# A change to a kernel

A Trainium2 kernel in raw Bass. Each change is traced through the code before it is run; then its result is given, and at the end why.

## The inputs

From the reference program:

~~~python
kernel_name = 'mk_perceiver_d2_seqx_r4_5b85a5'
~~~

The reference program's inputs, by name, type and shape:

~~~text
x: float32 [64, 64, 256]
ctx_1024: float32 [64, 256, 256]
mask_BxS2_ik0: int32 [64, 256]
L0_xattn_Wq: float32 [256, 256]
L0_xattn_bq: float32 [256]
L0_xattn_Wk: float32 [256, 256]
L0_xattn_bk: float32 [256]
L0_xattn_Wv: float32 [256, 256]
L0_xattn_bv: float32 [256]
L0_xattn_Wo: float32 [256, 256]
L0_xattn_bo: float32 [256]
L0_attn_context: float32 [2, 512, 192]
L0_attn_Wq: float32 [256, 1024]
L0_attn_Wk: float32 [192, 1024]
L0_attn_Wv: float32 [192, 1024]
L0_attn_Wout: float32 [1024, 256]
L0_attn_bout: float32 [256]
L0_ffn_ew: float32 [6, 3]
L0_ffn_act_w: float32 [6]
L0_ffn_We: float32 [20, 256, 256]
L0_ffn_be: float32 [20, 256]
L0_ffn_Wq: float32 [6, 256, 256]
L0_ffn_Wk: float32 [6, 256, 256]
L0_ffn_Wv: float32 [6, 256, 256]
L0_ffn_Wo: float32 [6, 256, 256]
L0_ffn_ln_g: float32 [256]
L0_ffn_ln_b: float32 [256]
L1_attn_A: float32 [16]
L1_attn_W_b: float32 [16, 256]
L1_attn_b_b: float32 [16]
L1_attn_W_c: float32 [256, 16]
L1_attn_b_c: float32 [256]
L1_attn_D: float32 [256]
L1_attn_W_t: float32 [1, 256]
L1_attn_b_t: float32 [1]
L1_attn_W_o: float32 [256, 256]
L1_attn_b_o: float32 [256]
L1_ffn_W_fc: float32 [1024, 256]
L1_ffn_b_fc: float32 [1024]
L1_ffn_A_fc: float32 [16, 256]
L1_ffn_B_fc: float32 [1024, 16]
L1_ffn_W_proj: float32 [256, 1024]
L1_ffn_b_proj: float32 [256]
L1_ffn_A_proj: float32 [16, 1024]
L1_ffn_B_proj: float32 [256, 16]
~~~

## The kernel

This version passes the check below. Parts that the changes do not touch are left out, as marked.

~~~python
from contextlib import ExitStack
import concourse.bass as bass
from concourse import mybir
F32 = mybir.dt.float32
I32 = mybir.dt.int32
ALU = mybir.AluOpType
ACT = mybir.ActivationFunctionType
AX = mybir.AxisListType
RMAX = bass.bass_isa.ReduceOp.max
P = 128
B, S, D = 64, 64, 256
TOK = B * S
CTX = 256
# ... lines 14 to 19 left out
NODES, PREV = 6, 5
# ... lines 21 to 39 left out
    def sem(self, name):
        self.sems.append(self.nc.alloc_semaphore(f"{self.stage}_{name}"))
        return self.sems[-1]
# ... lines 43 to 64 left out
class BlockNorm:
    def __init__(self, mem, const, bank_pair, name="", eps="eps"):
# ... lines 67 to 81 left out
    def vector_stats(self, dve, n, x):
        for s in range(SUB):
            ins = dve.bn_stats(self.stats[:, s, :], x[:, s, :])
        ins.then_inc(self.stats_ready, 1)
        dve.wait_ge(self.stats_ready, n + 1)
        dve.memset(self.cell[:, :], 0.0)
        for s in range(SUB):
            ins = dve.bn_aggr(self.mean_var[:, s, :], self.stats[:, s, :])
        ins.then_inc(self.var_ready, 1)
    def gpsimd_rstd(self, pool, n):
        pool.wait_ge(self.var_ready, n + 1)
        pool.tensor_tensor(self.var_eps[:, :], self.mean_var[:, :, 1], self.eps[:, 0:SUB], ALU.add).then_inc(self.eps_added, 1)
        pool.wait_ge(self.eps_added, n + 1)
        pool.tensor_tensor(self.rstd[:, :], self.var_eps[:, :], self.mhalf[:, 0:SUB], ALU.pow).then_inc(self.rstd_ready, 1)
    def vector_apply(self, dve, n, x, has_last, xn=None):
# ... lines 97 to 100 left out
        for s in range(SUB):
            ins = dve.tensor_scalar(xn[:, s, :], x[:, s, :], self.mean_var[:, s, 0:1], self.rstd[:, s:s + 1],
                                    ALU.subtract, ALU.mult)
        ins.then_inc(self.xn_ready, 1)
# ... lines 105 to 126 left out
class FfnWeights:
# ... lines 128 to 130 left out
    HI, LO = 0, 1
# ... lines 132 to 244 left out
    def vector_straight_through(self, dve, m):
        src, q = self.flat(self.w[self.NAMES[m]]), self.flat(self.wq[self.NAMES[m]])
        dve.wait_ge(self.quant_step, (m + 1) * 4 + 1)
        dve.tensor_tensor(q, q, src, ALU.subtract).then_inc(self.rest_found, 1)
# ... lines 249 to 295 left out
    def gpsimd_lo(self, pool, first, end):
        for n in range(first, end):
            out, _, _, split = self.products[n]
            pool.wait_ge(self.w_hi, n + 1)
            pool.tensor_tensor(split[self.LO], out, split[self.HI].bitcast(F32), ALU.subtract).then_inc(self.w_lo, 1)
# ... lines 301 to 352 left out
def stage_masked_attention(nc, mem, const, front, x_in, ctx_in, mask_in, W_turned, b_columns, b_o):
# ... lines 354 to 360 left out
    ROW, ROWS = 4, 2 * DIM
# ... lines 362 to 364 left out
    HI, LO = 0, 1
# ... lines 366 to 444 left out
    Q, K, V, O = range(4)
# ... lines 446 to 485 left out
    def _(pool):
# ... lines 487 to 498 left out
        def normalise(u, k):
# ... lines 500 to 502 left out
            pool.tensor_tensor(xn[:, :], x_of(u), mean_var[:, 0:1].to_broadcast([P, D]), ALU.subtract).then_inc(centred, 1)
# ... lines 504 to 685 left out
    def _(act):
# ... lines 687 to 699 left out
        def copy_q(v_):
# ... lines 701 to 703 left out
            for oh in range(DH):
                ins = act.activation(qT[:, HI, oh].rearrange("p b q -> p (b q)"), ring[1][:, oh * P:(oh + 1) * P], ACT.Identity, bias=bias[:, Q, oh:oh + 1])
            ins.then_inc(q_hi, 1)
# ... lines 707 to 712 left out
        def exp(u, t):
            b, s = t // PER_BATCH, t % PER_BATCH
            act.wait_ge(min_found, u * STEPS + t + 1)
            for i in range(2):
                p = s * 2 + i
                ins = act.activation(prob[:, b, p, :], prob[:, b, p, :], ACT.Exp, bias=row_min[:, b, p:p + 1], scale=-1.0,
                                     accum_out=row_sum[:, b, p:p + 1])
            ins.then_inc(exp_done, 1)
# ... lines 721 to 767 left out
    def _(dve):
# ... lines 769 to 779 left out
        def find_min(u, k, t):
# ... lines 781 to 789 left out
            for i in range(2):
                p = s * 2 + i
                ins = dve.tensor_tensor_reduce(prob[:, b, p, :], score[p % ROW][:, p // ROW * CTX:(p // ROW + 1) * CTX],
                                               shut[:, k, b, :], 1.0, 3.4e38, ALU.add, ALU.min,
                                               row_min[:, b, p:p + 1])
            ins.then_inc(min_found, 1)
# ... lines 796 to 800 left out
        def low(dst, src, hi):
            return dve.tensor_tensor(dst, src, hi.bitcast(F32), ALU.subtract)
        def low_biased(dst, src, b, hi):
            return dve.scalar_tensor_tensor(dst, src, b, hi.bitcast(F32), ALU.add, ALU.subtract)
        def q_lo(v_):
            dve.wait_ge(q_hi, v_ + 1)
            for oh in range(DH):
                lo, hi = (qT[:, part, oh].rearrange("p b q -> p (b q)") for part in (LO, HI))
                ins = low_biased(lo, ring[1][:, oh * P:(oh + 1) * P], bias[:, Q, oh:oh + 1], hi)
            ins.then_inc(q_copied, 1)
# ... lines 811 to 813 left out
        def ctx_lo(v_, k):
            dve.wait_ge(ctx_hi, v_ + 1)
            low(ctxT[:, LO].rearrange("p h c -> p (h c)"), ctx_sb[:, k].rearrange("p h c -> p (h c)"),
# ... lines 817 to 831 left out
        def finish(u, k):
            dve.wait_ge(bias_added, u + 1)
            dve.wait_ge(y_mm, u + 2)
            dve.tensor_tensor(x_of(u), ring[0][:, 0:D], x_of(u), ALU.add).then_inc(y_ready, 1)
        def body(u, k, first, last):
# ... lines 837 to 863 left out
            if not first:
                finish(u - 1, 1 - k)
# ... lines 866 to 882 left out
        low(w_kv[:, :, LO].rearrange(merge), wT[:, K:V + 1].rearrange(merge), w_kv[:, :, HI].rearrange(merge)).then_inc(w_lo, 1)
# ... lines 884 to 902 left out
        finish(UNITS - 1, 1)
def stage_wide_attention(nc, mem, const, front, x_out):
# ... lines 905 to 913 left out
    HI, LO = 0, 1
# ... lines 915 to 1033 left out
    def _(sp):
# ... lines 1035 to 1042 left out
        def unit(pair, par, n, u_par, edge):
# ... lines 1044 to 1050 left out
            if h == HEADS - 1 and n >= 2:
                store(n - 2)
        def store(n):
            sp.wait_ge(y_added, n * 2 + ((HEADS - 1) * NBLK + 1) * 2)
            sp.dma_start(block_rows(x_out[n * BLK:(n + 1) * BLK, :]), x_all[:, n * SUB:(n + 1) * SUB, :]).then_inc(y_stored, 16)
# ... lines 1056 to 1058 left out
        for n in (NBLK - 2, NBLK - 1):
            store(n)
        sp.wait_ge(y_stored, 16 * NBLK)
    @block.gpsimd
    def _(pool):
# ... lines 1064 to 1079 left out
        def take_rest(u, s):
# ... lines 1081 to 1085 left out
            pool.tensor_tensor(parts[:, s % 2, LO, :], prob[:, s % 2, :], parts[:, s % 2, HI, :], ALU.subtract).then_inc(part_lo, 1)
# ... lines 1087 to 1230 left out
    def _(act):
# ... lines 1232 to 1239 left out
        def normalise(n):
# ... lines 1241 to 1243 left out
            for s in range(SUB):
                at = n * SUB + s
                ins = act.activation(xn_of(n)[:, s, :], x_all[:, at, :], ACT.Identity, bias=shift[:, at:at + 1], scale=rstd[:, at:at + 1])
            ins.then_inc(xn_ready, 1)
# ... lines 1248 to 1322 left out
    def _(dve):
        def low(dst, src, hi):
            return dve.tensor_tensor(dst, src, hi.bitcast(F32), ALU.subtract)
        def weights_lo(count, par):
            dve.wait_ge(w_hi, count)
            low(w_qo_split[:, par, LO, :], w_qo[:, par, :], w_qo_split[:, par, HI, :]).then_inc(w_lo, 1)
        def kv_lo_part(par, i, bank, count):
            dve.wait_ge(kv_hi, count)
            dve.scalar_tensor_tensor(kv_dst(par, i, LO), bank, down[:, K_AT if i < 2 else V_AT], kv_dst(par, i, HI), ALU.mult, ALU.subtract)\
                .then_inc(kv_lo, 1)
        def query_lo(u, u_par):
            dve.wait_ge(q_hi, u + 1)
            dve.scalar_tensor_tensor(qT[:, u_par, LO, :], query_ps[:, :], down[:, Q_AT], qT[:, u_par, HI, :], ALU.mult, ALU.subtract).then_inc(q_lo, 1)
        def output_lo(half, hf):
            dve.wait_ge(o_hi, half + 1)
            dve.scalar_tensor_tensor(oT[:, hf, LO, :], pv_banks[hf][:, :], v_up, oT[:, hf, HI, :].bitcast(F32), ALU.mult, ALU.subtract)\
                .then_inc(o_lo, 1)
        def add_output(half, hf, n, u_par):
            dve.wait_ge(y_ready, half + 1)
            for s in range(hf * 2, hf * 2 + 2):
                x = x_all[:, rows(n * SUB + s, 1), :].rearrange("p s d -> p (s d)")
                ins = dve.scalar_tensor_tensor(x, misc_ps[:, s % 2 * D:(s % 2 + 1) * D], inv_sum[:, u_par, s:s + 1], x, ALU.mult, ALU.add)
            ins.then_inc(y_added, 1)
# ... lines 1346 to 1387 left out
        def turned_lo(n, t, bank):
            dve.wait_ge(xn_hi, n * DH + t + 1)
            block = slice(n * BLK, (n + 1) * BLK)
            low(xnT[:, LO, t, block], bank[:, :], xnT[:, HI, t, block]).then_inc(xn_lo, 1)
        def stats_of(n):
            for s in range(n * SUB, (n + 1) * SUB):
                ins = dve.bn_stats(stats[:, s, :], x_all[:, s, :])
            ins.then_inc(stats_ready, 1)
            dve.wait_ge(stats_ready, n + 1)
            for s in range(n * SUB, (n + 1) * SUB):
                ins = dve.bn_aggr(mean_var[:, s, :], stats[:, s, :])
            ins.then_inc(var_ready, 1)
# ... lines 1400 to 1439 left out
def stage_cell(nc, mem, const, x_in, ew, act_w, W_pairs, W_own, b_columns, ln_g, ln_b, x_out):
    HEADS = 8
    DIM = D // HEADS
    ROW = HEADS // DH
# ... lines 1444 to 1450 left out
    HI, LO = 0, 1
    PASSES = ((HI, HI), (HI, LO), (LO, HI))
    F32R = mybir.dt.float32r
    MAT = DH * D
    EDGE_AT, OUT_AT, FUSED_AT, SET = 0, MAT, 2 * MAT, 5 * MAT
# ... lines 1456 to 1459 left out
    norm = BlockNorm(mem, const, None)
    last_norm = BlockNorm(mem, const, None, name="last_", eps="eps_cell")
    set_dram = nc.dram_tensor("cell_weights", (NODES, P, 3 * MAT), F32, kind="Internal").ap()
    w_stage = mem.sb("w_stage", [P, SET])
    stage_cell = mem.sb("stage_cell", [P, 1])
    w_set = mem.sb("w_set", [P, 2, SET], F32R)
    ew_sb = mem.sb("ew", [P, NODES * 3])
    act_sb = mem.sb("act_w", [P, NODES])
    be = mem.sb("be", [P, DH, EDGES])
# ... lines 1469 to 1473 left out
    x_ln = mem.sb("x_ln", [P, SUB, D])
    xn = mem.sb("xn", [P, 2, SUB, D])
    x_res = mem.sb("x_res", [P, 2, SUB, D])
    qT = mem.sb("qT", [P, DH, BLK])
    kT = mem.sb("kT", [P, DH, BLK])
    v = mem.sb("v", [P, 2, SUB, 2, P])
    prob = mem.sb("prob", [P, 2, ROW, BLK])
    row_max = mem.sb("row_max", [P, ROW, GROUPS])
    row_sum = mem.sb("row_sum", [P, ROW, GROUPS])
    inv_sum = mem.sb("inv_sum", [P, ROW, GROUPS])
    probT = mem.sb("probT", [P, ROW, BLK])
    oT = mem.sb("oT", [P, 2, DH, BLK], F32R)
    z = mem.sb("z", [P, SUB, D])
    odd_fused = x_res[:, :, :, :].rearrange("p x s d -> p (x s d)")[:, 0:3 * MAT]
    w_loaded = mem.sem("w_loaded")
    rows_loaded = mem.sem("rows_loaded")
    raw_loaded = [mem.sem(f"raw_loaded{i}") for i in range(8)]
    fused_ready = mem.sem("fused_ready")
    fused_done = mem.sem("fused_done")
    staged = mem.sem("staged")
    stage_stored = [mem.sem(f"stage_stored{i}") for i in range(2)]
    set_loaded = mem.sem("set_loaded")
    set_hi = mem.sem("set_hi")
    set_lo = mem.sem("set_lo")
    biases_done = mem.sem("biases_done")
    input_hi = mem.sem("input_hi")
    attended = mem.sem("attended")
    attended_hi = mem.sem("attended_hi")
    attended_lo = mem.sem("attended_lo")
    node_hi = mem.sem("node_hi")
    acc_ready = mem.sem("acc_ready")
    acc_copied = mem.sem("acc_copied")
    proj_ready = mem.sem("proj_ready")
    proj_copied = mem.sem("proj_copied")
    x_loaded = mem.sem("x_loaded")
    res_loaded = [mem.sem(f"res_loaded{i}") for i in range(2)]
    ring_ready = mem.sem("ring_ready")
    ring_copied = mem.sem("ring_copied")
    score_ready = mem.sem("score_ready")
    max_found = mem.sem("max_found")
    subtracted = mem.sem("subtracted")
    exp_done = mem.sem("exp_done")
    summed = mem.sem("summed")
    inv_ready = mem.sem("inv_ready")
    prob_ready = mem.sem("prob_ready")
    res_ready = mem.sem("res_ready")
    z_step = mem.sem("z_step")
# ... lines 1521 to 1534 left out
    def made_of(c):
        return w_stage[:, FUSED_AT:SET] if c % 2 == 0 else odd_fused
    def weight(part, at, ih, cols):
        return w_set[:, part, at + ih * D + cols.start:at + ih * D + cols.stop]
    def half(h):
        return slice(h * P, (h + 1) * P)
    def fused_at(f):
        return FUSED_AT + f * MAT
    def set_number(i, c):
        return i * NODES + c + 1
# ... lines 1545 to 1555 left out
    def output_at(X, final):
        return EARLY_AT if final and X == 1 else Q_AT
# ... lines 1558 to 1573 left out
    def _(sp):
# ... lines 1575 to 1591 left out
            sp.wait_ge(fused_ready, n - RAW + 1)
            load_pair(n)
            if (n - RAW) % 3 == 2:
                store_set((n - RAW) // 3)
        for c in range((PAIRS - RAW) // 3, NODES):
            store_set(c)
        sp.wait_ge(norm.xn_ready, 1)
        sp.dma_start(x_ln[:, :, :], block_rows(x_in[BLK:2 * BLK, :])).then_inc(x_loaded, 16)
        def body(i, last):
            for X in range(2):
                if not isinstance(i, int) or i >= 1:
                    sp.wait_ge(y_stored[X], i * 16)
                elif X == 0:
                    sp.wait_ge(stage_stored[1], STORED)
                sp.dma_start(x_res[:, X], block_rows(x_in[rows((i * 2 + X) * BLK, BLK), :])).then_inc(res_loaded[X], 16)
            if not last:
                for X in range(2):
                    sp.wait_ge(norm.xn_ready, (i + 1) * 2 + X)
                    sp.dma_start(x_ln[:, :, :], block_rows(x_in[rows(((i + 1) * 2 + X) * BLK, BLK), :])).then_inc(x_loaded, 16)
        rounds(sp, body)
    @block.gpsimd
# ... lines 1613 to 1622 stand in the diff
    @block.tensor
    def _(pe):
        pe.wait_ge(w_loaded, 16 * W_LOADS)
        for n in range(PAIRS):
            e = edge[n // 3][n % 3]
            pe.wait_ge(raw_loaded[n % RAW], 16 * (n // RAW + 1))
            for oh in range(DH):
                at = n * DH + oh
                for mh in range(DH):
                    mm = pe.matmul(bias_bank[:, at:at + 1], raw(n, RAW_W)[:, mh, oh * P:(oh + 1) * P], be[:, mh, e:e + 1],
                                   start=(mh == 0), stop=(mh == DH - 1))
            if n >= ROW:
                pe.wait_ge(fused_done, n - ROW + 1)
            for ih in range(DH):
                for mh in range(DH):
                    mm = pe.matmul(score[n % ROW][:, ih * D:(ih + 1) * D], raw(n, RAW_EDGE)[:, mh, ih * P:(ih + 1) * P],
                                   raw(n, RAW_W)[:, mh, :], start=(mh == 0), stop=(mh == DH - 1))
            mm.then_inc(fused_ready, 1)
        pe.wait_ge(fused_done, 3 * NODES)
        pe.wait_ge(biases_done, 1)
        def ring_bank(use, n):
# ... lines 1644 to 1646 left out
        def turn_input(blk, X, banks=score):
            pe.wait_ge(norm.xn_ready, blk + 1)
# ... lines 1649 to 1661 left out
        def project_k(c, X, halves=range(DH)):
# ... lines 1663 to 1687 left out
                            mm = pe.matmul(score[r][b * S:(b + 1) * S, s * P + hf * S:s * P + (hf + 1) * S],
                                           qT[r * DIM:(r + 1) * DIM, hf, tok], kT[r * DIM:(r + 1) * DIM, hf, tok],
                                           start=True, stop=True)
                            if s == SUB - 1 and b == 1 and hf == DH - 1:
                                mm.then_inc(score_ready, 1)
        def turn_early(use, a, X):
            for r in range(EARLY):
                pe.wait_ge(prob_ready, a * ROW + r + 1)
                dst = ring_bank(use + r, r)
                for s in range(SUB):
                    mm = pe.transpose(dst[:, s * P:(s + 1) * P], prob[:, X, r, s * P:(s + 1) * P], ident[:, :])
                mm.then_inc(ring_ready, 1)
        def turn_late(use, a, X):
            for r in range(EARLY, ROW):
                pe.wait_ge(prob_ready, a * ROW + r + 1)
                dst = ring_bank(use + LATE_AT + r - EARLY, r)
                for s in range(SUB):
                    mm = pe.transpose(dst[:, s * P:(s + 1) * P], prob[:, X, r, s * P:(s + 1) * P], ident[:, :])
                mm.then_inc(ring_ready, 1)
        def add_edge(oh, a, c, X, set_no, use):
            if oh == 0:
                if not isinstance(a, int) or a >= 1:
                    pe.wait_ge(acc_copied, a * DH)
                if X == 0:
                    pe.wait_ge(set_lo, set_no * 2 + 1)
            src = node[:, X, :, place(source[c][0])]
            for j, (a_, b_) in enumerate(PASSES):
                for ih in range(DH):
                    if oh == DH - 1 and j == 2 and ih == DH - 1:
                        pe.wait_ge(ring_copied, use + LATE_AT + ROW - EARLY)
                    pe.matmul(acc[oh][:, :], weight(a_, EDGE_AT, ih, half(oh)), src[:, b_, ih, :],
                              start=(j == 0 and ih == 0), stop=False)
        def attend(X):
            for s in range(SUB):
                for b in range(2):
                    tok = slice(s * P + b * S, s * P + (b + 1) * S)
                    for hf in range(DH):
                        keys = slice(hf * S, (hf + 1) * S)
                        for r in range(ROW):
                            mm = pe.matmul(ring[hf][r * DIM:(r + 1) * DIM, tok], v[keys, X, s, b, r * DIM:(r + 1) * DIM],
                                           probT[keys, r, tok], start=True, stop=True)
                        if s == SUB - 1 and b == 1:
                            mm.then_inc(attended, 1)
        def add_output(a):
            for ih in range(DH):
                pe.wait_ge(attended_lo, a * DH + ih + 1)
                for oh in range(DH):
                    for j, (a_, b_) in enumerate(PASSES):
                        mm = pe.matmul(acc[oh][:, :], weight(a_, OUT_AT, ih, half(oh)), oT[:, b_, ih, :], start=False,
                                       stop=(ih == DH - 1 and j == 2))
                    if ih == DH - 1:
                        mm.then_inc(acc_ready, 1)
        def turn_output(use, n):
            for pair in range(SUB // 2):
                dst = ring_bank(use + pair, n + pair)
                for s in range(2):
                    for h in range(DH):
                        mm = pe.transpose(dst[:, s * D + h * P:s * D + (h + 1) * P],
                                          last_node[:, h, (2 * pair + s) * P:(2 * pair + s + 1) * P], ident[:, :])
                mm.then_inc(ring_ready, 1)
        turn_input(0, 0)
        pe.wait_ge(set_lo, 2)
        pe.wait_ge(proj_copied, DH)
        project_v(0, 0)
        project_k(0, 0)
        project_q(0, 0, 0, 0)
        turn_input(1, 1, acc)
        scores(0, 6)
        pe.wait_ge(proj_copied, 6 + DH)
        project_q(DH, 0, 0, 1)
        scores_free(1, DH)
        project_k(0, 1)
        scores_free(1)
        project_v(0, 1)
        scores(DH, 2 * 6)
        turn_early(2 * DH, 0, 0)
        def body(i, last):
            for c, X in slots():
                a = attention(i, c, X)
                final = last and c == NODES - 1
                use = ring_end_at(i, X) if final else ring_at(i, c, X)
                set_no = set_number(i, c)
                add_edge(0, a, c, X, set_no, use)
                turn_late(use, a, X)
                add_edge(1, a, c, X, set_no, use)
                attend(X)
                if final:
                    add_output(a)
                    if X == 0:
                        turn_early(use + EARLY_AT, a + 1, 1)
                    pe.wait_ge(acc_copied, (a + 1) * DH)
                    turn_output(use + output_at(X, final), 0)
                elif c < NODES - 1:
                    scores_free(a + 2, DH)
                    if X == 0:
                        pe.wait_ge(set_lo, set_no * 2 + 2)
                    behind = source[c + 1][2] == c
                    project_k(c + 1, X, range(1) if behind else range(DH))
                    add_output(a)
                    turn_early(use + EARLY_AT, a + 1, 1 - X)
                    if behind:
                        project_k(c + 1, X, range(1, DH))
                        pe.wait_ge(acc_copied, (a + 1) * DH)
                    scores_free(a + 2)
                    project_v(c + 1, X)
                    if source[c + 1][2] != c:
                        pe.wait_ge(acc_copied, (a + 1) * DH)
                    project_q(use + Q_AT, Q_AT, c + 1, X)
                    scores(use + Q_AT, proj_at(i, c, X) + PROJ_SLOT)
                else:
                    scores_free(a + 2, DH)
                    turn_input((i + 1) * 2 + X, X)
                    add_output(a)
                    turn_early(use + EARLY_AT, a + 1, 1 - X)
                    pe.wait_ge(acc_copied, (a + 1) * DH)
                    turn_output(use + Q_AT, 0)
                    scores_free(a + 2)
                    if X == 0:
                        pe.wait_ge(set_lo, set_no * 2 + 2)
                    pe.wait_ge(proj_copied, proj_at(i, c, X) + DH)
                    project_v(0, X)
                    project_k(0, X)
                    project_q(use + Q_AT + DH, Q_AT + DH, 0, X)
                    scores(use + Q_AT + DH, proj_at(i, c, X) + PROJ_LAST)
        rounds(pe, body)
    @block.scalar
    def _(act):
        def load_own(c):
            act.dma_start(w_stage[:, 0:FUSED_AT], W_own[c]).then_inc(set_loaded, 16)
        load_own(0)
        act.wait_ge(staged, 1)
        act.activation(w_set[:, HI, FUSED_AT:SET], w_stage[:, FUSED_AT:SET], ACT.Copy).then_inc(set_hi, 2)
        act.wait_ge(biases_done, 1)
        def load_set(c):
            load_own(c)
            act.dma_start(w_stage[:, FUSED_AT:SET], set_dram[c]).then_inc(set_loaded, 16)
        def split_own(number, c):
            act.wait_ge(set_loaded, 16 if isinstance(number, int) and number == 1 else number * 32)
            for at, factor in ((EDGE_AT, ew_sb[:, 3 * c:3 * c + 1]), (OUT_AT, act_sb[:, c:c + 1])):
                ins = act.activation(w_set[:, HI, at:at + MAT], w_stage[:, at:at + MAT], ACT.Copy, scale=factor)
            ins.then_inc(set_hi, 1)
        def split_fused(number):
            act.activation(w_set[:, HI, FUSED_AT:SET], w_stage[:, FUSED_AT:SET], ACT.Copy).then_inc(set_hi, 1)
        def copy_input(proj, X, banks=score):
# ... lines 1832 to 1842 left out
        def copy_v(proj, X):
            for pair in range(SUB // 2):
                src = score[2 + pair][:, :].rearrange("p (s d) -> p s d", s=2)
                act.wait_ge(proj_ready, proj + pair + 1)
                for hf in range(DH):
                    for b in range(2):
                        ins = act.activation(v[hf * S:(hf + 1) * S, X, 2 * pair:2 * pair + 2, b, :],
                                             src[b * S:(b + 1) * S, :, hf * P:(hf + 1) * P], ACT.Copy)
                ins.then_inc(proj_copied, 1)
# ... lines 1852 to 1862 left out
        act.dma_start(w_stage[:, FUSED_AT:SET], set_dram[0]).then_inc(set_loaded, 16)
# ... lines 1864 to 1869 left out
            for r in range(EARLY):
                act.wait_ge(ring_ready, use + r + 1)
                act.activation(probT[:, r, :], ring[r % 2][:, :], ACT.Copy).then_inc(ring_copied, 1)
        copy_early(2 * DH)
        act.wait_ge(set_loaded, 32)
        split_fused(1)
        def store(i, X):
            act.wait_ge(y_ready, i * 2 + X + 1)
            act.dma_start(block_rows(x_out[rows((i * 2 + X) * BLK, BLK), :]), x_res[:, X]).then_inc(y_stored[X], 16)
        def body(i, last):
            for c, X in slots():
                a = attention(i, c, X)
                final = last and c == NODES - 1
                use = ring_end_at(i, X) if final else ring_at(i, c, X)
                other = not (final and X == 1)
                for r in range(EARLY, ROW):
                    act.wait_ge(ring_ready, use + LATE_AT + r - EARLY + 1)
                    act.activation(probT[:, r, :], ring[r % 2][:, :], ACT.Copy).then_inc(ring_copied, 1)
                if other:
                    for r in range(ROW // 2):
                        exp(a + 1, r, 1 - X)
# ... lines 1891 to 1896 stand in the diff
                behind = c < NODES - 1 and source[c + 1][2] == c
                if c < NODES - 1:
                    copy_k(proj_at(i, c, X), c + 1, range(1) if behind else range(DH))
                elif not last:
                    copy_input(proj_at(i, c, X), X)
                for oh in range(DH):
                    act.wait_ge(acc_ready, a * DH + oh + 1)
                    if c < NODES - 1:
                        act.activation(node[:, X, HI, place(c), oh, :], acc[oh][:, :], ACT.Identity, bias=edge_bias[:, c, oh:oh + 1])\
                            .then_inc(node_hi, 1)
                    else:
                        act.activation(last_node[:, oh, :], acc[oh][:, :], ACT.Identity, bias=edge_bias[:, c, oh:oh + 1])\
                            .then_inc(acc_copied, 1)
                if other:
                    copy_early(use + EARLY_AT)
                if behind:
                    copy_k(proj_at(i, c, X), c + 1, range(1, DH))
                if c == NODES - 1:
                    for pair in range(SUB // 2):
                        if pair == 0 and not (isinstance(i, int) and i == 0 and X == 0):
                            act.wait_ge(y_ready, i * 2 + X)
                        act.wait_ge(ring_ready, use + output_at(X, final) + pair + 1)
                        act.activation(z[:, 2 * pair:2 * pair + 2, :].rearrange("p s d -> p (s d)"), ring[pair % 2][:, :], ACT.Copy)\
                            .then_inc(ring_copied, 1)
                if X == 0 and not final:
                    act.wait_ge(set_lo, set_number(i, c) * 2 + 2)
                    load_set((c + 1) % NODES)
                if X == 1 and not final:
                    split_own(set_number(i, c) + 1, (c + 1) % NODES)
                if c < NODES - 1:
                    copy_v(proj_at(i, c, X) + DH, X)
                    copy_q(use + Q_AT, Q_AT, c + 1)
                else:
                    if not last:
                        copy_v(proj_at(i, c, X) + DH, X)
# ... lines 1932 to 1938 stand in the diff
        for X in range(2):
            act.wait_ge(y_stored[X], 16 * ITER)
    @block.vector
    def _(dve):
        def normalise(blk, X, turned):
            dve.wait_ge(x_loaded, (blk + 1) * 16)
            norm.vector_stats(dve, blk, x_ln)
            if turned is not None:
                dve.wait_ge(proj_ready, turned)
            norm.vector_apply(dve, blk, x_ln, False, xn[:, X])
        def low(dst, src, hi, bias=None):
            if bias is None:
                return dve.tensor_tensor(dst, src, hi.bitcast(F32), ALU.subtract)
            return dve.scalar_tensor_tensor(dst, src, bias, hi.bitcast(F32), ALU.add, ALU.subtract)
        dve.wait_ge(w_loaded, 16 * W_LOADS)
        for c in range(NODES):
            made = made_of(c)
            if c >= 2:
                dve.wait_ge(stage_stored[c % 2], 16 * (c // 2))
                if c == 2:
                    dve.wait_ge(set_hi, 2)
                    low(w_set[:, LO, FUSED_AT:SET], w_stage[:, FUSED_AT:SET], w_set[:, HI, FUSED_AT:SET]).then_inc(set_lo, 2)
                    dve.wait_ge(set_lo, 2)
            dve.tensor_scalar(edge_bias[:, c, :], be[:, :, edge[c][0]], ew_sb[:, 3 * c:3 * c + 1], None, ALU.mult)
            for f in range(3):
                n = 3 * c + f
                dve.wait_ge(fused_ready, n + 1)
                ins = dve.tensor_scalar(made[:, f * MAT:(f + 1) * MAT], score[n % ROW][:, :], ew_sb[:, n:n + 1], None, ALU.mult)
                ins.then_inc(fused_done, 1)
            dve.wait_ge(fused_done, 3 * (c + 1))
            dve.memset(stage_cell[:, :], 0.0).then_inc(staged, 1)
            if c == 1:
                normalise(0, 0, None)
                dve.wait_ge(rows_loaded, 32)
        for n in range(3 * NODES):
            ins = dve.tensor_scalar(fused_bias[:, n // 3, n % 3, :], bias_bank[:, n * DH:(n + 1) * DH], ew_sb[:, n:n + 1], None, ALU.mult)
        ins.then_inc(biases_done, 1)
        def groups(t):
            return t.rearrange("p (g k) -> p g k", k=S)
        def split_own(number, c):
            dve.wait_ge(set_hi, number * 2 + 1)
            for at, factor in ((EDGE_AT, ew_sb[:, 3 * c:3 * c + 1]), (OUT_AT, act_sb[:, c:c + 1])):
# ... lines 1981 to 1989 stand in the diff
                low(node[:, X, LO, place(-1), h, :], banks[h][:, :], node[:, X, HI, place(-1), h, :]).then_inc(proj_copied, 1)
        def subtract_max(a, X, rows):
            for r in rows:
                dve.wait_ge(score_ready, a * ROW + r + 1)
                dve.tensor_reduce(row_max[:, r, :], groups(score[r][:, :]), AX.X, ALU.max).then_inc(max_found, 1)
                dve.wait_ge(max_found, a * ROW + r + 1)
                dve.tensor_tensor(groups(prob[:, X, r, :]), groups(score[r][:, :]),
                                  row_max[:, r, :].unsqueeze(2).to_broadcast([P, GROUPS, S]), ALU.subtract).then_inc(subtracted, 1)
        def add_up(a, X, r):
            dve.wait_ge(exp_done, a * ROW + r + 1)
            dve.tensor_reduce(row_sum[:, r, :], groups(prob[:, X, r, :]), AX.X, ALU.add).then_inc(summed, 1)
        def invert_and_divide(a, X, part):
            some = slice(0, EARLY) if part == 0 else slice(EARLY, ROW)
            dve.wait_ge(summed, a * ROW + some.stop)
            dve.reciprocal(inv_sum[:, some, :], row_sum[:, some, :]).then_inc(inv_ready, 1)
            dve.wait_ge(inv_ready, a * 2 + part + 1)
            for r in range(some.start, some.stop):
                dve.tensor_tensor(groups(prob[:, X, r, :]), groups(prob[:, X, r, :]),
                                  inv_sum[:, r, :].unsqueeze(2).to_broadcast([P, GROUPS, S]), ALU.mult).then_inc(prob_ready, 1)
        def add_bias(i, X):
            dve.wait_ge(res_loaded[X], (i + 1) * 16)
            dve.tensor_tensor(x_res[:, X], x_res[:, X], b_row[:, :].unsqueeze(1).to_broadcast([P, SUB, D]), ALU.add).then_inc(res_ready, 1)
        def finish(i, X, last):
            blk = i * 2 + X
            use = ring_end_at(i, X) if last else ring_at(i, NODES - 1, X)
            dve.wait_ge(ring_copied, use + output_at(X, last) + DH)
            last_norm.vector_stats(dve, blk, z)
            last_norm.vector_apply(dve, blk, z, False, z)
            dve.wait_ge(last_norm.xn_ready, blk + 1)
            dve.tensor_tensor(z[:, :, :], z[:, :, :], g_row[:, :].unsqueeze(1).to_broadcast([P, SUB, D]), ALU.mult).then_inc(z_step, 1)
            dve.wait_ge(res_ready, blk + 1)
            dve.wait_ge(z_step, blk + 1)
            dve.tensor_tensor(x_res[:, X], x_res[:, X], z[:, :, :], ALU.add).then_inc(y_ready, 1)
        input_rest(0, 0)
        normalise(1, 1, None)
        split_own(1, 0)
        input_rest(1, 1, acc)
        subtract_max(0, 0, range(ROW))
        for r in range(ROW):
            add_up(0, 0, r)
        for part in range(2):
            invert_and_divide(0, 0, part)
        def body(i, last):
            for c, X in slots():
                a = attention(i, c, X)
                final = last and c == NODES - 1
# ... lines 2036 to 2049 stand in the diff
                    invert_and_divide(a + 1, 1 - X, 0)
                if c == NODES - 1 and not last:
                    input_rest((i + 1) * 2 + X, X)
                if other:
                    for r in range(ROW // 2, ROW):
                        add_up(a + 1, 1 - X, r)
                if c < NODES - 1:
                    for oh in range(DH):
                        dve.wait_ge(node_hi, node_at(i, c, X) + oh + 1)
                        low(node[:, X, LO, place(c), oh, :], acc[oh][:, :], node[:, X, HI, place(c), oh, :], edge_bias[:, c, oh:oh + 1])\
                            .then_inc(acc_copied, 1)
                if other:
                    invert_and_divide(a + 1, 1 - X, 1)
                if X == 1 and not final:
                    split_own(set_number(i, c) + 1, (c + 1) % NODES)
                if c == 1:
                    add_bias(i, X)
                if c in (3, 4) and X == 0 and not last:
# ... lines 2068 to 2074 stand in the diff
    PAIR = 2 * S
    UNITS = TOK // PAIR
    NBUF = 8
    KT = CTX // P
    ident, mhalf = const["ident"], const["mhalf"]
    x_sb = mem.sb("x", [P, NBUF, D])
    ctx_sb = mem.sb("ctx", [P, NBUF, 2, KT, D])
    stats = mem.sb("stats", [P, 2, 6])
    cell = mem.sb("cell", [P, 1])
    mean_var = mem.sb("mean_var", [P, NBUF, 2])
    var_eps = mem.sb("var_eps", [P, 2, 1])
    rstd = mem.sb("rstd", [P, NBUF, 1])
    xn = mem.sb("xn", [P, 2, D])
    xnT = mem.sb("xnT", [P, 2, DH, P])
    ctxT = mem.sb("ctxT", [P, 2, DH, 2 * CTX])
    row_max = mem.sb("row_max", [P, 2])
    neg_max = mem.sb("neg_max", [P, 2])
    prob = mem.sb("prob", [P, 2, CTX])
    row_sum = mem.sb("row_sum", [P, 2])
    inv_sum = mem.sb("inv_sum", [P, 2])
    probT = mem.sb("probT", [P, 2, KT, P])
# ... lines 2096 to 2142 left out
    def _(pool):
        def store(u, k):
            pool.wait_ge(var_ready, u + 1)
            pool.tensor_tensor(var_eps[:, k % 2, :], mean_var[:, k, 1:2], const["eps"][:, 0:1], ALU.add).then_inc(eps_added, 1)
            pool.wait_ge(eps_added, u + 1)
            pool.tensor_tensor(rstd[:, k, :], var_eps[:, k % 2, :], mhalf[:, 0:1], ALU.pow).then_inc(rstd_ready, 1)
        units(pool, store, lambda: None)
# ... lines 2150 to 2210 left out
    def _(act):
# ... lines 2212 to 2235 left out
        def step(u, k):
# ... lines 2237 to 2241 left out
            if exists(u, k, -1):
                store(u - 1, (k - 1) % NBUF)
        def store(u, k):
            act.wait_ge(y_ready, u + 1)
            act.dma_start(x_out[rows(u * PAIR, PAIR), :], y_sb[:, k % 2, :]).then_inc(y_stored[k % 2], 16)
        def tail():
            copy_probT(UNITS - 1, NBUF - 1)
            store(UNITS - 1, NBUF - 1)
# ... lines 2250 to 2254 left out
    def _(dve):
# ... lines 2256 to 2264 left out
        def ln_apply(u, k):
# ... lines 2266 to 2269 left out
            dve.tensor_scalar(xn[:, k % 2, :], x_sb[:, k, :], mean_var[:, k, 0:1], rstd[:, k, :],
                              ALU.subtract, ALU.mult).then_inc(xn_ready, 1)
# ... lines 2272 to 2279 left out
        def finish(u, k):
            j = k % 2
            dve.wait_ge(exp_done, u + 1)
            dve.reciprocal(inv_sum[:, j:j + 1], row_sum[:, j:j + 1]).then_inc(inv_ready, 1)
            dve.wait_ge(inv_ready, u + 1)
            dve.wait_ge(out_ready, u + 1)
            if exists(u, k, -2):
                dve.wait_ge(y_stored[j], 16 * ((u - j) // 2) if isinstance(u, int) else (u - j) * 8)
            dve.scalar_tensor_tensor(y_sb[:, j, :], out_ps[:, 0:D], inv_sum[:, j:j + 1], x_sb[:, k, :],
                                     ALU.mult, ALU.add).then_inc(y_ready, 1)
        def step(u, k):
# ... lines 2291 to 2295 left out
            if exists(u, k, -1):
                finish(u - 1, (k - 1) % NBUF)
# ... lines 2298 to 2303 left out
        units(dve, step, lambda: finish(UNITS - 1, NBUF - 1))
def stage_scan(nc, mem, const, ffn, x_in, A, W_b, b_b, W_c, b_c, D_skip, W_t, b_t, W_o, b_o):
# ... lines 2306 to 2309 left out
    HI, LO = 0, 1
# ... lines 2311 to 2317 left out
    norm = BlockNorm(mem, const, turn_banks)
# ... lines 2319 to 2389 left out
    def _(pool):
# ... lines 2391 to 2393 left out
        for n in range(8):
            norm.gpsimd_rstd(pool, n)
        ffn.gpsimd_lo(pool, 0, ffn.loras)
    @block.tensor
    def _(pe):
# ... lines 2399 to 2410 left out
        def project_in(n, first):
            pe.wait_ge(norm.turn_copied, (n + 1) * DH)
# ... lines 2413 to 2436 left out
        def step(n, j, first):
            if follows(n, 2):
                norm.tensor_turn(pe, n + 2, True)
# ... lines 2440 to 2453 left out
        for n in range(2):
            norm.tensor_turn(pe, n, n > 0)
# ... lines 2456 to 2460 left out
    def _(act):
        def copy_hi(n):
            if n >= TURNED:
                act.wait_ge(out_ready, (n - TURNED + 1) * 2)
            for h in range(DH):
                act.wait_ge(norm.turned, n * DH + h + 1)
# ... lines 2467 to 2503 left out
    def _(dve):
        def prepare():
# ... lines 2506 to 2514 left out
            for h in range(DH):
                ins = dve.tensor_scalar(woT_skip[:, h, :], woT[:, h, :], skip[:, h:h + 1], None, ALU.mult)
            ins.then_inc(prep_step, 1)
# ... lines 2518 to 2521 left out
            dve.tensor_tensor(in_split[:, LO], w_in[:, :, :], in_split[:, HI].bitcast(F32), ALU.subtract)
            dve.tensor_tensor(skip_split[:, LO], woT_skip[:, :, :], skip_split[:, HI].bitcast(F32), ALU.subtract)
            dve.wait_ge(prep_ready, 2)
            dve.tensor_tensor(w_state[:, :], out_banks[0][0:N + 1, 0:D], bo_row[:, :], ALU.add).then_inc(prep_done, 1)
        def stats_of(n):
# ... lines 2527 to 2530 left out
            norm.vector_stats(dve, n, of_block(n))
        def copy_lo(n):
            for h in range(DH):
                dve.wait_ge(turn_hi, n * DH + h + 1)
                hi, lo = (xnT[:, n % TURNED, part, h, :] for part in (HI, LO))
                dve.tensor_tensor(lo, turn_banks[h][:, :], hi.bitcast(F32), ALU.subtract).then_inc(norm.turn_copied, 1)
# ... lines 2537 to 2547 left out
        def finish(n):
            for half in range(2):
                x = x_all[:, rows(n * SUB + half * 2, 2), :].rearrange("p s d -> p (s d)")
                dve.wait_ge(out_ready, n * 2 + half + 1)
                dve.tensor_tensor(x, out_banks[half][:, :], x, ALU.add).then_inc(y_ready, 1)
        def step(n, j, first):
# ... lines 2554 to 2571 left out
            finish(n)
# ... lines 2573 to 2578 left out
            if follows(n, 3):
                norm.vector_apply(dve, n + 3, of_block(n + 3), True)
        for n in range(3):
# ... lines 2582 to 2584 left out
            norm.vector_apply(dve, n, of_block(n), n > 0)
# ... lines 2586 to 2590 left out
def stage_ffn(nc, mem, const, ffn, x_out):
    F, FT = ffn.F, ffn.FT
    HI, LO = 0, 1
# ... lines 2594 to 2597 left out
    norm = BlockNorm(mem, const, turn_banks)
# ... lines 2599 to 2614 left out
    def _(pool):
        def add_bias(n):
            pool.wait_ge(norm.xn_ready, n + 1)
            pool.tensor_tensor(of_block(n), of_block(n), ffn.out_bias[:, :].unsqueeze(1).to_broadcast([P, SUB, D]), ALU.add).then_inc(bias_added, 1)
        norm.gpsimd_rstd(pool, 0)
        add_bias(0)
        with pool.Fori(1, NBLK) as n:
            norm.gpsimd_rstd(pool, n)
            add_bias(n)
    @block.tensor
    def _(pe):
        keep_clock(pe, const["ident"], out_banks[1], 32)
        norm.tensor_turn(pe, 0, False)
        keep_clock(pe, const["ident"], out_banks[1], 24)
        def fc(n, j, first, last):
            pe.wait_ge(norm.turn_copied, (n + 1) * DH)
# ... lines 2631 to 2652 left out
        def step(n, j, first, last):
            fc(n, j, first, last)
            if not last:
                norm.tensor_turn(pe, n + 1, True)
# ... lines 2657 to 2659 left out
    def _(act):
        def turned_hi(n):
            for h in range(DH):
                act.wait_ge(norm.turned, n * DH + h + 1)
# ... lines 2664 to 2673 left out
        def store(n, j, first, last):
            act.wait_ge(y_ready, (n + 1) * 2)
            act.dma_start(block_rows(x_out[rows(n * BLK, BLK), :]), of_block(n)).then_inc(y_stored, 16)
        def step(n, j, first, last):
# ... lines 2678 to 2680 left out
            store(n, j, first, last)
# ... lines 2682 to 2685 left out
    def _(dve):
        def normalise(n):
            norm.vector_stats(dve, n, of_block(n))
            norm.vector_apply(dve, n, of_block(n), not isinstance(n, int) or n > 0)
        def finish(n):
            dve.wait_ge(bias_added, n + 1)
            for half in range(2):
                x = x_all[:, rows(n * SUB + half * 2, 2), :].rearrange("p s d -> p (s d)")
                dve.wait_ge(out_ready, n * 2 + half + 1)
                dve.tensor_tensor(x, out_banks[half][:, :], x, ALU.add).then_inc(y_ready, 1)
        def low(dst, src, hi):
            return dve.tensor_tensor(dst, src, hi.bitcast(F32), ALU.subtract)
        def turned_lo(n):
            for h in range(DH):
                dve.wait_ge(xn_hi, n * DH + h + 1)
                low(xnT[:, LO, h, :], turn_banks[h][:, :], xnT[:, HI, h, :]).then_inc(norm.turn_copied, 1)
        def split_hidden(n, first):
            for t in range(FT):
# ... lines 2704 to 2706 left out
                low(hT[:, LO, t, :], hidden[:, t, :], hT[:, HI, t, :]).then_inc(hidden_lo, 1)
        def step(n, j, first, last):
# ... lines 2709 to 2713 left out
            finish(n)
# ... lines 2715 to 2729 left out
        mem = Memory(nc, outer, "const")
# ... lines 2731 to 2783 left out
~~~

## The check

Each version is built for the chip and then run in the instruction-level simulator with its race detector on. The run must end, and the outputs must be finite and agree with the reference within bounds. A version can fail by a data race, a semaphore race, a deadlock, NaN or inf, wrong values, a read of memory that it has not written, or a refusal by the build. The simulator fills memory that was never written with NaN and refuses most reads of bytes that still belong to an earlier tile. The race detector takes semaphore waits and drains, with what follows from them, as order. Queue order serves between TensorE's matmuls and transposes, except in the row-tile case below; on another engine it does not order a compute instruction's write after an earlier compute instruction's read, whatever the distance. It also counts as data races, when nothing orders them, two engines on one PSUM bank and 32-partition quadrant, reads included; two matmuls from different row tiles of one tiling mode into one bank and quadrant; and two Pool instructions in which different Q7 cores both read or both write the same 16 partitions, the cores being counted from each operand's start partition. A wait on an engine's compute instruction covers its earlier compute instructions. Most reads of SBUF or PSUM bytes last written under another tensor's name are refused, padding included.

## Change 1, to the kernel above

~~~diff
--- before.py
+++ after.py
@@ -1613,10 +1613,16 @@
     def _(pool):
         for X in range(2):
             norm.gpsimd_rstd(pool, X)
+        def split_fused(number):
+            pool.wait_ge(set_hi, number * 2 + 2)
+            pool.tensor_tensor(w_set[:, LO, FUSED_AT:SET], w_stage[:, FUSED_AT:SET], w_set[:, HI, FUSED_AT:SET].bitcast(F32), ALU.subtract)\
+                .then_inc(set_lo, 1)
         def body(i, last):
-            for X in range(2):
-                if not last:
-                    norm.gpsimd_rstd(pool, (i + 1) * 2 + X)
+            for c in range(NODES):
+                if not (last and c == NODES - 1):
+                    split_fused(set_number(i, c))
+                if c in (3, 4) and not last:
+                    norm.gpsimd_rstd(pool, (i + 1) * 2 + c - 3)
             for X in range(2):
                 last_norm.gpsimd_rstd(pool, i * 2 + X)
         rounds(pool, body)
@@ -1891,6 +1897,8 @@
                 for hf in range(DH):
                     act.wait_ge(attended, a * DH + hf + 1)
                     act.activation(oT[:, HI, hf, :], ring[hf][:, :], ACT.Identity, bias=fused_bias[:, c, 2, hf:hf + 1]).then_inc(attended_hi, 1)
+                if final and X == 1:
+                    store(i, 0)
                 if other:
                     for r in range(ROW // 2, ROW):
                         exp(a + 1, r, 1 - X)
@@ -1932,7 +1940,8 @@
                     if not last:
                         copy_k(proj_at(i, c, X) + 2 * DH, 0)
                         copy_q(use + Q_AT + DH, Q_AT + DH, 0)
-                    store(i, X)
+                    if not (final and X == 0):
+                        store(i, X)
                 if X == 1 and not final:
                     split_fused(set_number(i, c) + 1)
         rounds(act, body)
@@ -1981,9 +1990,6 @@
                 ins = dve.scalar_tensor_tensor(w_set[:, LO, at:at + MAT], w_stage[:, at:at + MAT], factor, w_set[:, HI, at:at + MAT].bitcast(F32),
                                                ALU.mult, ALU.subtract)
             ins.then_inc(set_lo, 1)
-        def split_fused(number):
-            dve.wait_ge(set_hi, number * 2 + 2)
-            low(w_set[:, LO, FUSED_AT:SET], w_stage[:, FUSED_AT:SET], w_set[:, HI, FUSED_AT:SET]).then_inc(set_lo, 1)
         def input_rest(blk, X, banks=score):
             for h in range(DH):
                 dve.wait_ge(input_hi, blk * DH + h + 1)
@@ -2036,14 +2042,13 @@
                 other = not (final and X == 1)
                 if other:
                     subtract_max(a + 1, 1 - X, range(ROW // 2))
-                if X == 0:
-                    if not final:
-                        split_fused(set_number(i, c))
                 if other:
                     subtract_max(a + 1, 1 - X, range(ROW // 2, ROW))
                 for hf in range(DH):
                     dve.wait_ge(attended_hi, a * DH + hf + 1)
                     low(oT[:, LO, hf, :], ring[hf][:, :], oT[:, HI, hf, :], fused_bias[:, c, 2, hf:hf + 1]).then_inc(attended_lo, 1)
+                if final and X == 1:
+                    finish(i, 0, last)
                 if other:
                     for r in range(ROW // 2):
                         add_up(a + 1, 1 - X, r)
@@ -2068,7 +2073,7 @@
                     Y = c - 3
                     turned = Y * 6 + DH if isinstance(i, int) and i == 0 else proj_at(i, NODES - 1, Y) - PROJ_ROUND + DH
                     normalise((i + 1) * 2 + Y, Y, turned)
-                if c == NODES - 1:
+                if c == NODES - 1 and not (final and X == 0):
                     finish(i, X, last)
         rounds(dve, body)
 def stage_context_attention(nc, mem, const, x_in, ctx_in, x_out):
~~~

### Trace

1. The diff, in order.
- Pool: gains `split_fused(number)`, which waits on `set_hi`, reads `w_stage[:, FUSED_AT:SET]` and the HI half of `w_set`, writes the LO half and increments `set_lo`. The `norm.gpsimd_rstd` calls move to c = 3 and 4.
- ACT: `store(i, 0)` moves from the end of the final X=0 slot to the final X=1 slot, after the `oT` HI copies.
- DVE: loses the `split_fused` definition and its call in X=0 slots.
- DVE: `finish(i, 0, last)` moves into the final X=1 slot, after `attended_lo`.

2. Operands of the new Pool instruction. All three are in SBUF, so Pool's lack of a PSUM port is not touched. Each covers 128 partitions from partition 0 and 5*MAT-2*MAT = 3*512 = 1536 elements, so every Q7 core stays on its own 16 partitions. The output is F32R and the HI input is bitcast to F32, the same types as in the removed DVE form. Bytes are written by ACT (HI) and by the `set_dram` load (`w_stage`). ACT's `split_fused` reads the stage after `set_loaded`, and Pool follows ACT through `set_hi`. This closes.

3. Who increments `set_lo` now. DVE's preamble adds 2 (total 2). DVE `split_own(n)` waits `set_hi >= 2n+1` and adds 1, meant to give 2n+1. Pool `split_fused(n)` waits `set_hi >= 2n+2` and adds 1, meant to give 2n+2. Before the change both came from the in-order DVE stream. Now two engines raise one semaphore, and both directions of ordering need a proof.

4. Direction Pool n before DVE n+1. ACT in an X=0 slot runs `act.wait_ge(set_lo, set_number(i, c) * 2 + 2)` before `load_set`, and in the X=1 slot its `split_own(n+1)` raises `set_hi` to 2n+3. DVE waits for that value. For n=1: ACT waits `set_lo >= 4`, then `set_hi` becomes 5, then DVE adds. Pool's increment for n is therefore ordered before DVE's for n+1.

5. Direction DVE n before Pool n, first trip n=1. ACT raises `set_hi` to 4 in `split_fused(1)`, after `copy_early(2 * DH)`. That waits on `ring_ready`, from PE `turn_early(2 * DH, 0, 0)`, which waits `prob_ready`. DVE raises `prob_ready` in `invert_and_divide(0, 0, part)`, later in its stream than `split_own(1, 0)`. A wait on an instruction covers the earlier ones, so 3 precedes 4. This trip closes.

6. Same direction, n=2, i=0, c=0, X=1 (a=1 if attention numbers count slots). DVE in this slot issues: `acc_copied` lows, `invert_and_divide(a + 1, 1 - X, 1)`, then `split_own(2, 1)`, which waits `set_hi >= 5` and takes `set_lo` to 5. ACT issues: `copy_early`, `split_own(2, 1)` (`set_hi` = 5), `copy_v`, `copy_q`, `split_fused(2)` (`set_hi` = 6). Pool waits for 6. Is there an ACT wait between 5 and 6 that needs a DVE instruction at or after DVE's `split_own`?
- `copy_v` waits `proj_ready` from PE `project_v`. PE before it waits `scores_free(a + 2)`, whose body is unprinted but whose DVE supplier by name, `subtract_max(a+1)`, is issued earlier in this slot, and `acc_copied (a + 1) * DH`, also earlier.
- `copy_q` follows PE `project_q`, again behind `acc_copied`.
- ACT's `split_fused` itself has no wait.
So every visible DVE event on that path precedes `split_own(2, 1)` in the DVE stream. Nothing printed makes ACT's 6 depend on DVE's 5.

7. Consequence. After `set_hi` = 6 and with `set_lo` = 4, DVE's increment and Pool's increment are unordered. PE in the next X=0 slot waits in `add_edge`: `pe.wait_ge(set_lo, set_no * 2 + 1)`, that is 5. Either increment can meet it. If Pool's comes first, PE reads `weight(a_, EDGE_AT, ...)` in LO while DVE may still be writing it. Can the wait be saved by duration? Pool's pass over 1536 elements is longer than DVE's two passes of 512, but duration is not order for the detector.

8. Middle and last trips. For c = 1 to 4 at X=1 the slot has the shape of step 6, giving n = 3, 4, 5 and 6. For c = 5, X=1, not last, ACT runs `store(i, 1)` before `split_fused`, waiting `y_ready >= 2i+2` from DVE `finish(i, 1)`, which follows DVE's `split_own`. There the order holds. The gap is thus at the five inner slots of every round, not at the first trip or the wrap.

9. Overwrite of LO fused by Pool while PE still projects? Pool follows ACT's `split_fused(n)`, which follows `copy_v` and `copy_q`, hence PE's projections with set n-1; at the wrap `copy_k` is there also. Does a stage reload overtake Pool's read? `load_set` waits `set_lo >= 2n+2`, which takes both increments. Both close.

10. The rstd move. At c=3 Pool does `split_fused(6i+4)`, needing only ACT's work at the end of slot (2, 1), then rstd for block 2(i+1). DVE `normalise` at c=3, X=0 waits on it. The last-norm rstd follows the c=5 split, whose HI came from slot (4, 1). Pool keeps block order and no cycle appears.

11. The moved finish and store. In the final X=1 slot DVE runs `finish(i, 0, last)` after `attended_lo`; its `ring_copied` count was supplied by ACT in the X=0 slot. ACT's `store(i, 0)` waits `y_ready >= 2i+1`, after both `attended_hi` increments that DVE needs. ACT's next `z` copy waits `y_ready >= i*2+1`, so `z` is not overwritten early. `res_ready` was raised at c=1. No deadlock here.

12. Weighing. The moved finish, the rstd order and the buffers hold. The fault is that `set_lo` is raised by DVE and Pool with no order for n = 2 to 6, while PE waits on the odd value between them. The possible read of half-written own weights is secondary to that ambiguous wait. The forecast is a semaphore race on `set_lo`; the remaining doubt is whether an unprinted wait in `copy_q` or `project_q` reaches past DVE's `split_own`.

Verdict before the run: it fails with a semaphore race (chance of passing: 8 in 100).

### Result

The version failed with a semaphore race.

~~~text
SemaphoreRace: Pool (I-15067) increments semaphore 131:cell_set_lo from 5 to 6 and is not ordered after PE (I-16120)'s wait for it >= 5, which can be met by DVE (I-27015) (incremented it to 5) and also by this update: on hardware the wait may pass after either.
~~~

## Trying a fix

Steps 6 and 7 found this. I-15067 is Pool's `split_fused(2)` taking `set_lo` from 5 to 6, I-27015 is DVE's `split_own(2, 1)`, and I-16120 is PE's `add_edge` wait for 5. Pool's increment must be ordered after DVE's, for every set number.

~~~diff
--- before.py
+++ after.py
@@ -1616,4 +1616,5 @@
         def split_fused(number):
             pool.wait_ge(set_hi, number * 2 + 2)
+            pool.wait_ge(set_lo, number * 2 + 1)
             pool.tensor_tensor(w_set[:, LO, FUSED_AT:SET], w_stage[:, FUSED_AT:SET], w_set[:, HI, FUSED_AT:SET].bitcast(F32), ALU.subtract)\
                 .then_inc(set_lo, 1)
~~~

Pool now waits for 2n+1, so its increment follows the DVE increment that PE counted. DVE's next one still follows through ACT's wait for 2n+2 and `set_hi`. That wait now also covers DVE's read of the own stage before its reload. No cycle appears, since DVE's `split_own(n)` needs nothing of Pool's split n. What remains is a second fault hidden by this one, in left-out lines or the moved `finish`. Chance of passing: 88 in 100.

The patched version passed the check.

The run confirms that one added wait is enough for the check; the patched version was not run on a chip. It cures the fault. The forecast's "That wait now also covers DVE's read of the own stage" is wrong in "now": `load_set` already waited for 2n+2, which took both increments. Given up is the overlap of Pool's fused split with DVE's own split of the same set. The try's "must be ordered after DVE's" is too strict: an order after PE's wait for 2n+1 would satisfy the rule too. So would a semaphore of Pool's own, with PE's and ACT's waits split over the two. The order after PE's wait was not run.

## Why change 1 failed

An increment that a wait did not count, but that could meet it in place of one it counted, is safe only when it is ordered after that wait or after the increments that the wait counted. Pool's was neither. Before the change both stood in DVE's one stream, own before fused.

A chip could be harmed. The Trainium skill's architecture overview says engines run in parallel and synchronise only through semaphores. How likely the harmful timing is was not run.

The trace in hindsight. The forecast was right, and by the real cause. Steps 6 and 7 decided it.

Step 10 is false for the last round: "The last-norm rstd follows the c=5 split". The code skips that split when `last and c == NODES - 1`, so there it follows the c=4 split. Nothing turned on it.

Step 6 puts PE's `acc_copied` wait before `project_v` without a condition. The code has it there only where `source[c + 1][2] == c`, from a table that is not printed; otherwise it stands between `project_v` and `project_q`. Its DVE supplier comes before `split_own` either way, so nothing turned on this.

Step 6 leaned on unprinted bodies of `scores_free`, `copy_q` and `project_q`. The result settles that none of them orders the pair. The patched version keeps the moved `finish`, `store` and rstd calls, so the closures of steps 10 and 11 hold under the check.

To carry over. When one of two alternating increments of a shared semaphore moves to another engine, check for each trip that every increment which a wait does not count is ordered after that wait or after the increments that it counted, and look hardest at waits on the value between the two.
